# A change to a kernel

A Trainium2 kernel in raw Bass. Each change is traced through the code before it is run; then its result is given, and at the end why.

## The inputs

From the reference program:

~~~python
kernel_name = 'mk_adaln_d1_jaxref_r4_47b42b'
~~~

The reference program's inputs, by name, type and shape:

~~~text
L0_attn_input_: float32 [4, 512, 512]
L0_attn_in_proj_w: float32 [3136, 512]
L0_attn_conv1d_weight: float32 [2048, 1, 4]
L0_attn_conv1d_bias: float32 [2048]
L0_attn_z_bias: float32 [1024]
L0_attn_D: float32 [64]
L0_attn_out_proj_w: float32 [512, 1024]
L0_ffn_weight: float32 [512, 512]
L0_ffn_bias: float32 [512]
L0_c: float32 [4, 512]
L0_wmod: float32 [512, 3072]
~~~

## The kernel

This version passes the check below. Parts that the changes do not touch are left out, as marked.

~~~python
from contextlib import ExitStack
import concourse.bass as bass
from concourse import mybir
F32 = mybir.dt.float32
F32R = mybir.dt.float32r
ALU = mybir.AluOpType
ACT = mybir.ActivationFunctionType
P = 128
NB, L, D = 4, 512, 512
DI, NG, NS, NH = 1024, 8, 64, 64
HD = DI // NH
HG = NH // NG
KC = D // P
Q = 128
NC = L // Q
GP = NG // 2
NT = 6
KS = 4
BIG = 16384.0
DT_MAX = 87.0
EPS = 1e-5
# ... lines 22 to 38 left out
def wait(eng, sem, count):
    if not isinstance(count, int) or count > 0:
        eng.wait_ge(sem, count)
class Shared:
    pass
def adaln_kernel(nc, x, w_in, conv_w, conv_b, z_bias, d_skip, w_out, w_ffn, b_ffn, cond, w_mod, out):
    with ExitStack() as ctx:
        s = Shared()
        def sb(name, shape, dt=F32):
            return ctx.enter_context(nc.sbuf_tensor(name, shape, dt))
        s.bank = [ctx.enter_context(nc.psum_tensor(f"bank{i}", [P, 512], F32)) for i in range(8)]
        s.ident = sb("ident", [P, P])
        s.tri = sb("tri", [P, P])
        s.mod_t = sb("mod_t", [P, 4, KC, NB])
        s.y_d = nc.dram_tensor("y_scratch", (NG * P, NB * L), F32).ap()
        s.ea_d = nc.dram_tensor("ea_scratch", (NB * NH, L), F32).ap()
        s.dd_d = nc.dram_tensor("dd_scratch", (NB * NH, L), F32).ap()
        s.a_d = nc.dram_tensor("a_scratch", (2, NB * NH, L), F32).ap()
        s.na_d = nc.dram_tensor("na_scratch", (2, NB * NH, L), F32).ap()
        s.cd_d = nc.dram_tensor("cd_scratch", (NH, NB * NC), F32).ap()
        s.g_d = nc.dram_tensor("gate_scratch", (2, NB, D), F32).ap()
        with ExitStack() as main_ctx:
            def sbm(name, shape, dt=F32):
                return main_ctx.enter_context(nc.sbuf_tensor(name, shape, dt))
            s.h_hi = sbm("h_hi", [P, NB, KC, L], F32R)
            s.h_lo = sbm("h_lo", [P, NB, KC, L], F32R)
            s.w_hi = sbm("w_hi", [P, NT, KC, P], F32R)
            s.w_lo = sbm("w_lo", [P, NT, KC, P], F32R)
            s.R = sbm("R", [R_ALL, 2, 2, HG * Q], F32R)
            s.Lm = sbm("Lm", [R_ALL, 2, 2, Q], F32R)
            s.wend = sbm("wend", [P, GP, NB, NC, 2 * HG])
            s.gpc = sbm("gpc", [P, GP, 4 * (KS + 1) + 2])
            prologue(nc, s, x, w_in, conv_w, conv_b, z_bias, d_skip, cond, w_mod)
            main_part(nc, s, w_in)
        tail_part(nc, s, x, w_out, w_ffn, b_ffn, out)
def tile_rows(gp, t):
    if t < 2:
        return (2 * gp + t) * P
    if t < 4:
        return gp * P + (DI if t == 2 else DI + NG * NS)
    return (2 * gp + t - 4) * P + DI + 2 * NG * NS
def prologue(nc, s, x, w_in, conv_w, conv_b, z_bias, d_skip, cond, w_mod):
    with ExitStack() as ctx:
        def sb(name, shape, dt=F32):
# ... lines 83 to 106 stand in the diff
        sc_ready, sct_pe, sct_ready = sem("sc_ready"), sem("sct_pe"), sem("sct_ready")
# ... lines 108 to 237 stand in the diff
                dve.bn_stats(st[:, i % 2, :], xt[:, i % 4, :]).then_inc(ln_bn, 1)
                dve.wait_ge(ln_bn, i + 1)
                if i >= 2:
                    dve.wait_ge(ln_rs, i - 1)
                    dve.wait_ge(ln_n, i - 1)
                dve.bn_aggr(mv[:, i % 2, :], st[:, i % 2, :]).then_inc(ln_st, 1)
            def normalize(i):
                dve.wait_ge(ln_rs, i + 1)
                if i >= 2:
# ... lines 247 to 328 stand in the diff
            dve.tensor_scalar(rabs[:, 1, :], rabs[:, 1, :], 0.25, None, ALU.max).then_inc(gate_v, 1)
# ... lines 330 to 460 stand in the diff
    with ExitStack() as ctx:
        def sb(name, shape, dt=F32):
            return ctx.enter_context(nc.sbuf_tensor("m_" + name, shape, dt))
        def sem(name):
            return ctx.enter_context(nc.semaphore("m_" + name))
        wraw = sb("wraw", [P, 2, D])
        wst = sb("wst", [P, 2, 2 * P])
        gcs = sb("gcs", [P, 22])
        cd = sb("cd", [P, GP, HG, NB * NC])
        cv, th = sb("cv", [P, 2, L]), sb("th", [P, 2, L])
        xs, gate = sb("xs", [P, 2, 2, L]), sb("gate", [P, 2, 2, L])
        Bt = sb("Bt", [P, 2, L])
        Ct = sb("Ct", [P, 2, 2, L])
        ea, dd = sb("ea", [P, 2, 2, L]), sb("dd", [P, 2, 2, L])
        E, M = sb("E", [P, 4, 4 * Q]), sb("M", [P, 4, 4 * Q])
        Gm = sb("Gm", [P, 2, Q])
        Xp = sb("Xp", [P, 2, 2 * HG, 32])
        Xw = sb("Xw", [P, 2, HG * HD])
        BTs = sb("BTs", [P, P])
        S, S1 = sb("S", [P, HG * HD]), sb("S1", [P, HG * HD])
        y1 = sb("y1", [P, 2, 2, L])
        t1 = sb("t1", [P, 2, L])
        A, DB, YB, GB, SB = s.bank[0:2], s.bank[2:4], s.bank[4:6], s.bank[6], s.bank[7]
        cd_ready, zeroed, gcs_ready = sem("cd_ready"), sem("zeroed"), sem("gcs_ready")
        rl_ready, eb_ready, wraw_ready = ([sem(f"{n}{i}") for i in range(2)] for n in ("rl_ready", "eb_ready", "wraw_ready"))
        in_done, lin_done, tap_done, conv_done, tanh_done, silu_done = (
            sem(n) for n in ("in_done", "lin_done", "tap_done", "conv_done", "tanh_done", "silu_done"))
        d_done, exp_done, prep_done, gm_done, m_done, yd_done = (
            sem(n) for n in ("d_done", "exp_done", "prep_done", "gm_done", "m_done", "yd_done"))
        bt_done, bt_read, xp_done, xw_done, st_done, s_part, s_new, yo_done = (
            sem(n) for n in ("bt_done", "bt_read", "xp_done", "xw_done", "st_done", "s_part", "s_new", "yo_done"))
        yo_scaled, y1_done, t1_done, t2_done, y_out, y_stored = (
            sem(n) for n in ("yo_scaled", "y1_done", "t1_done", "t2_done", "y_out", "y_stored"))
        w_pe, w_copied, w_hi_done, w_lo_done = sem("w_pe"), sem("w_copied"), sem("w_hi_done"), sem("w_lo_done")
        block = ctx.enter_context(nc.Block())
        def run(eng, step):
            for b in range(4):
# ... lines 498 to 512 left out
        def _(sp):
            a_v = s.a_d.rearrange("r (b g q h) t -> r b g q h t", b=NB, g=GP, q=2)
# ... lines 515 to 519 left out
            def load_decays(st, c):
                for h in range(HG):
                    sp.dma_start(s.R[R_POS + h:R_ALL:HG, c % 2, :, h * Q:(h + 1) * Q].bitcast(F32),
                                 a_v[:, st.b, st.gp, :, h, tok(c)]).then_inc(rl_ready[c % 2], 16)
# ... lines 524 to 532 left out
            def load_weights(gp, t):
                for_pair = w_rows(gp, t)
                sp.dma_start(wraw[:, t % 2, :], for_pair).then_inc(wraw_ready[t % 2], 16)
# ... lines 536 to 574 left out
        def _(pe):
# ... lines 576 to 589 left out
            def decays(st, c, sl):
                q, hh = sl // 2, sl % 2
                if sl == 0:
                    pe.wait_ge(rl_ready[c % 2], st.n(2 * 160, (c // 2 + 1) * 160))
                wait(pe, exp_done, st.n(16, 4 * c + sl - 1))
                pe.matmul(DB[sl % 2][:, :], s.Lm[:, c % 2, q, :], s.R[:, c % 2, q, hh * 512:(hh + 1) * 512],
                          start=True, stop=True).then_inc(d_done, 1)
# ... lines 597 to 607 left out
            def weights(gp, n):
                t, hh = n // 2, n % 2
# ... lines 610 to 670 left out
        def _(act):
            def linear(st, t):
# ... lines 673 to 676 left out
                scale, bias = (gcs[:, o + KS - 1:o + KS], gcs[:, o + KS:o + KS + 1]) if t < 4 else (1.0, gcs[:, 16 + t:17 + t])
# ... lines 678 to 842 left out
        def _(pool):
# ... lines 844 to 864 left out
            def split(gp, n):
                w = slice(2 * (n % 2), 2 * (n % 2) + 2)
                src = wst[:, n % 2, :].rearrange("p (k r) -> p k r", k=2)
                pool.wait_ge(w_copied, gp * 12 + n + 1)
                pool.tensor_tensor(s.w_lo[:, n // 2, w, :], src, s.w_hi[:, n // 2, w, :].bitcast(F32),
                                   ALU.subtract).then_inc(w_lo_done, 1)
# ... lines 871 to 891 left out
def tail_part(nc, s, x, w_out, w_ffn, b_ffn, out):
    with ExitStack() as ctx:
        def sb(name, shape, dt=F32):
            return ctx.enter_context(nc.sbuf_tensor("t_" + name, shape, dt))
        def sem(name):
            return ctx.enter_context(nc.semaphore("t_" + name))
# ... lines 898 to 903 left out
        half, eps = sb("half", [P, 1]), sb("eps", [P, 1])
        wo_raw, wf_raw = sb("wo_raw", [P, 2, DI]), sb("wf_raw", [P, 2, D])
        alpha, bias = sb("alpha", [P, D]), sb("bias", [P, D])
# ... lines 907 to 910 left out
        xt, x2 = sb("xt", [P, TT, D]), sb("x2", [P, TT, D])
        att, xn = sb("att", [P, 2, D]), sb("xn", [P, 2, D])
        st_, mv, rstd = sb("st", [P, 2, 6]), sb("mv", [P, 2, 2]), sb("rstd", [P, 2, 2])
        hf = sb("hf", [P, 2, KC, P])
        h_hi, h_lo = sb("h_hi", [P, 2, KC, P], F32R), sb("h_lo", [P, 2, KC, P], F32R)
        f1, o = sb("f1", [P, 2, D]), sb("o", [P, 2, D])
        OB, TB, FB, WB = s.bank[0:2], s.bank[2:4], s.bank[4:6], s.bank[6:8]
        d_wo, d_wf, d_y, d_x, d_out = (
            [sem(f"{n}{i}") for i in range(m)] for n, m in (("d_wo", 2), ("d_wf", 2), ("d_y", 4), ("d_x", 4), ("d_out", 2)))
        d_g, konst = sem("d_g"), sem("konst")
        w_pe, w_act, w_dve, sg_half = sem("w_pe"), sem("w_act"), sem("w_dve"), sem("sg_half")
# ... lines 922 to 986 left out
            def split(st):
                act.wait_ge(d_y[st.b], st.gp * 16 + 16)
                wait(act, op_done, st.n(1, -1))
                act.activation(y_hi[:, st.b % 2, :, :], yt[:, st.b, :, :], ACT.Copy).then_inc(yhi_done, 1)
# ... lines 991 to 1018 left out
            def split(st):
                pool.wait_ge(yhi_done, st.n(1, 1))
                pool.tensor_tensor(y_lo[:, st.b % 2, :, :], yt[:, st.b, :, :], y_hi[:, st.b % 2, :, :].bitcast(F32),
                                   ALU.subtract).then_inc(ylo_done, 1)
# ... lines 1023 to 1060 left out
            def normalize(st):
                dve.wait_ge(rs_done, st.n(1, 1))
                wait(dve, tr_done, st.n(1, -1))
                dve.tensor_scalar(xn[:, st.b % 2, :], x2[:, st.b, :], mv[:, st.b % 2, 0:1], rstd[:, st.b % 2, 1:2],
                                  ALU.subtract, ALU.mult).then_inc(xn_done, 1)
            def split(st):
                dve.wait_ge(hf_done, st.n(1, 1))
                wait(dve, ffn_done, st.n(1, -1))
                dve.tensor_copy(h_hi[:, st.b % 2, :, :], hf[:, st.b % 2, :, :]).then_inc(hhi_done, 1)
                dve.wait_ge(hhi_done, st.n(1, 1))
                dve.tensor_tensor(h_lo[:, st.b % 2, :, :], hf[:, st.b % 2, :, :], h_hi[:, st.b % 2, :, :].bitcast(F32),
                                  ALU.subtract).then_inc(hlo_done, 1)
# ... lines 1073 to 1121 left out
            def turn(st):
                i = st.b % 2
                pe.wait_ge(xn_done, st.n(1, 1))
                wait(pe, hf_done, st.n(1, -1))
                for k in range(KC):
                    ins = pe.transpose(TB[i][:, k * P:(k + 1) * P], xn[:, i, k * P:(k + 1) * P], s.ident[:, :])
                ins.then_inc(tr_done, 1)
# ... lines 1129 to 1188 left out
~~~

## The check

Each version is built for the chip and then run in the instruction-level simulator with its race detector on. The run must end, and the outputs must be finite and agree with the reference within bounds. A version can fail by a data race, a semaphore race, a deadlock, NaN or inf, wrong values, a read of memory that it has not written, or a refusal by the build. The simulator fills memory that was never written with NaN and refuses most reads of bytes that still belong to an earlier tile.

## Change 1, to the kernel above

~~~diff
--- before.py
+++ after.py
@@ -83,24 +83,23 @@
             return ctx.enter_context(nc.sbuf_tensor("p_" + name, shape, dt))
         def sem(name):
             return ctx.enter_context(nc.semaphore("p_" + name))
-        c4, th4, sc4 = sb("c4", [NB, D]), sb("th4", [NB, D]), sb("sc4", [NB, D])
         scT = sb("scT", [P, KC, NB])
         wm = sb("wm", [P, 2, KC, D])
         xt, xn = sb("xt", [P, 4, D]), sb("xn", [P, 2, D])
         st, mv, rstd = sb("st", [P, 2, 6]), sb("mv", [P, 2, 2]), sb("rstd", [P, 2, 2])
-        half = sb("half", [P, 1])
+        half, minus_one = sb("half", [P, 1]), sb("minus_one", [P, 1])
         hf = sb("hf", [P, 2, L])
         stage = sb("stage", [R_ALL, HG * Q])
         lstage = sb("lstage", [R_ALL, Q])
-        wa_raw = sb("wa_raw", [NH, D])
         wa_hi, wa_lo = sb("wa_hi", [P, KC, 192], F32R), sb("wa_lo", [P, KC, 192], F32R)
-        wraw = sb("wraw", [P, 2, D])
+        wraw, wst = sb("wraw", [P, 2, D]), sb("wst", [P, 2, 2 * P])
         rows, rabs, rsg = sb("rows", [NB, 2, D]), sb("rabs", [NB, 2, D]), sb("rsg", [NB, 2, D])
+        c4, th4, sc4 = rsg[:, 0, :], rabs[:, 0, :], rabs[:, 1, :]
         chunk_on = sb("chunk_on", [P, L])
-        dcol = sb("dcol", [P, 1])
-        r, e, den, sv, tt, pl, dt, tmp = [sb(f"a{i}", [P, L]) for i in range(8)]
-        ahi = sb("ahi", [P, L], F32R)
-        cde = sb("cde", [P, NC])
+        dcol, dhalf = sb("dcol", [P, 1]), sb("dhalf", [P, 1])
+        R_, E_, DEN, SV, TT_, PL, DT, TMP = [sb(f"a{i}", [P, 2, L]) for i in range(8)]
+        cde = sb("cde", [P, 2, NC])
+        wa_raw = TMP[0:NH, 0, :]
         d_c, d_wa, d_small, d_scr, d_gate = sem("d_c"), sem("d_wa"), sem("d_small"), sem("d_scr"), sem("d_gate")
         d_x, d_wm, d_w = [sem(f"d_x{i}") for i in range(4)], [sem(f"d_wm{i}") for i in range(2)], [sem(f"d_w{i}") for i in range(2)]
         konst, kcopy = sem("konst"), sem("kcopy")
@@ -108,130 +107,159 @@
         th_ready, mod_pe, mod_ready = sem("th_ready"), sem("mod_pe"), sem("mod_ready")
         gate_abs, gate_v, gate_ready = sem("gate_abs"), sem("gate_v"), sem("gate_ready")
         ln_bn, ln_st, ln_eps, ln_rs, ln_n = sem("ln_bn"), sem("ln_st"), sem("ln_eps"), sem("ln_rs"), sem("ln_n")
-        t_pe, h_act, h_hi, h_lo = sem("t_pe"), sem("h_act"), sem("h_hi"), sem("h_lo")
-        wa_pe, wa_act, wa_dve = sem("wa_pe"), sem("wa_act"), sem("wa_dve")
-        wt_pe, w_act, w_dve = sem("wt_pe"), sem("w_act"), sem("w_dve")
-        a_pe, a_act, a_v, we_pe, we_ev = sem("a_pe"), sem("a_act"), sem("a_v"), sem("we_pe"), sem("we_ev")
-        N_SMALL = 2 * 16 + GP + 2
-        A_DD, A_SUM, A_PARTS, A_END, A_EA, A_ALL = 23, 25, 29, 30, 31, 31
+        t_pe, h_hi, h_act = sem("t_pe"), sem("h_hi"), sem("h_act")
+        h_lo = [sem("h_lo_pool"), sem("h_lo_dve")]
+        wa_pe, wa_act, wa_dve, dh_ready = sem("wa_pe"), sem("wa_act"), sem("wa_dve"), sem("dh_ready")
+        wt_pe, w_act, w_pool = sem("wt_pe"), sem("w_act"), sem("w_pool")
+        a_pe, a_act, a_v, a_pool, we_pe, we_ev = sem("a_pe"), sem("a_act"), sem("a_v"), sem("a_pool"), sem("we_pe"), sem("we_ev")
+        N_SMALL = 10 + 2
+        A_DT, A_SUM, A_END, A_DD, A_LO, A_ALL = 14, 16, 17, 18, 19, 19
+        B_ABS, B_EXP, B_HI, B_EA, B_CD, B_WE, B_NEG, B_ALL = 1, 2, 3, 4, 5, 6, 7, 7
         SEC = [1, 0, 4, 3, 2, 5]
-        MOD_BANK = [6, 7, 0, 1]
+        MOD, DTB, GATE, WB, WE = (s.bank[6], s.bank[2]), s.bank[0:2], s.bank[3:5], s.bank[5:7], (s.bank[7], s.bank[0])
         block = ctx.enter_context(nc.Block())
         @block.sync
         def _(sp):
-            sp.dma_start(c4[:, :], cond).then_inc(d_c, 16)
             wmv = w_mod.rearrange("(k p) n -> p k n", p=P)
             xv = x.rearrange("b (t p) d -> (b t) p d", p=P)
-            sp.dma_start(xt[:, 0, :], xv[0]).then_inc(d_x[0], 16)
-            for n in range(2):
-                sp.dma_start(wm[:, n, :, :], wmv[:, :, SEC[n] * D:(SEC[n] + 1) * D]).then_inc(d_wm[n], 16)
-            for i in range(1, 4):
-                sp.dma_start(xt[:, i, :], xv[i]).then_inc(d_x[i], 16)
-            sp.dma_start(wa_raw[:, :], w_in[2 * DI + 2 * NG * NS:, :]).then_inc(d_wa, 16)
+            def load_x(i):
+                if i >= 4:
+                    sp.wait_ge(ln_n, i - 3)
+                sp.dma_start(xt[:, i % 4, :], xv[i]).then_inc(d_x[i % 4], 16)
+            def load_section(n):
+                if n >= 2:
+                    sp.wait_ge(mod_pe, n - 1)
+                sp.dma_start(wm[:, n % 2, :, :], wmv[:, :, SEC[n] * D:(SEC[n] + 1) * D]).then_inc(d_wm[n % 2], 16)
+            def load_weights(t):
+                if t >= 2:
+                    sp.wait_ge(wt_pe, 2 * (t - 2) + 2)
+                sp.dma_start(wraw[:, t % 2, :], w_in[tile_rows(0, t):tile_rows(0, t) + P, :]).then_inc(d_w[t % 2], 16)
+            sp.dma_start(c4, cond).then_inc(d_c, 16)
+            load_section(0)
+            load_x(0)
+            load_x(1)
+            load_section(1)
+            load_x(2)
+            load_x(3)
+            sp.dma_start(wa_raw, w_in[2 * DI + 2 * NG * NS:, :]).then_inc(d_wa, 16)
             for i in range(4, 16):
-                sp.wait_ge(ln_n, i - 3)
-                sp.dma_start(xt[:, i % 4, :], xv[i]).then_inc(d_x[i % 4], 16)
-            for n in range(2, 4):
-                sp.wait_ge(mod_pe, n - 1)
-                sp.dma_start(wm[:, n % 2, :, :], wmv[:, :, SEC[n] * D:(SEC[n] + 1) * D]).then_inc(d_wm[n % 2], 16)
-            for t in range(2):
-                sp.dma_start(wraw[:, t, :], w_in[tile_rows(0, t):tile_rows(0, t) + P, :]).then_inc(d_w[t], 16)
+                load_x(i)
+            load_weights(0)
+            load_weights(1)
+            for n in range(2, 6):
+                load_section(n)
+            for t in range(2, NT):
+                load_weights(t)
             for pb in range(2):
                 rows2 = slice(pb * P, pb * P + P)
-                n0 = A_ALL * pb
-                sp.wait_ge(a_v, n0 + A_DD)
-                sp.dma_start(s.dd_d[rows2, :], den[:, :]).then_inc(d_scr, 16)
-                sp.wait_ge(a_v, n0 + A_PARTS)
-                sp.dma_start(s.a_d[0, rows2, :], ahi[:, :].bitcast(F32)).then_inc(d_scr, 16)
-                sp.dma_start(s.a_d[1, rows2, :], sv[:, :]).then_inc(d_scr, 16)
-                sp.dma_start(s.na_d[0, rows2, :], r[:, :]).then_inc(d_scr, 16)
-                sp.dma_start(s.na_d[1, rows2, :], dt[:, :]).then_inc(d_scr, 16)
-                sp.wait_ge(a_v, n0 + A_EA)
-                sp.dma_start(s.ea_d[rows2, :], tt[:, :]).then_inc(d_scr, 16)
-                sp.wait_ge(a_act, 5 * pb + 5)
+                sp.wait_ge(a_v, A_ALL * pb + A_DD)
+                sp.dma_start(s.dd_d[rows2, :], DEN[:, pb, :]).then_inc(d_scr, 16)
+                sp.wait_ge(a_v, A_ALL * pb + A_LO)
+                sp.dma_start(s.a_d[0, rows2, :], E_[:, pb, :]).then_inc(d_scr, 16)
+                sp.dma_start(s.a_d[1, rows2, :], SV[:, pb, :]).then_inc(d_scr, 16)
+                sp.wait_ge(a_act, B_ALL * pb + B_NEG)
+                sp.dma_start(s.na_d[0, rows2, :], R_[:, pb, :]).then_inc(d_scr, 16)
+                sp.wait_ge(a_pool, 4 * pb + 4)
+                sp.dma_start(s.na_d[1, rows2, :], DT[:, pb, :]).then_inc(d_scr, 16)
+                sp.dma_start(s.ea_d[rows2, :], TT_[:, pb, :]).then_inc(d_scr, 16)
                 for q in range(2):
                     b = 2 * pb + q
                     with nc.allow_non_contiguous_dma(reason="a few decays per head"):
-                        sp.dma_start(s.cd_d[:, b * NC:(b + 1) * NC], cde[64 * q:64 * q + 64, :]).then_inc(d_scr, 16)
-            for n in range(4, 6):
-                sp.wait_ge(mod_pe, n - 1)
-                sp.dma_start(wm[:, n % 2, :, :], wmv[:, :, SEC[n] * D:(SEC[n] + 1) * D]).then_inc(d_wm[n % 2], 16)
-            for t in range(2, NT):
-                sp.wait_ge(wt_pe, 2 * (t - 2) + 2)
-                sp.dma_start(wraw[:, t % 2, :], w_in[tile_rows(0, t):tile_rows(0, t) + P, :]).then_inc(d_w[t % 2], 16)
+                        sp.dma_start(s.cd_d[:, b * NC:(b + 1) * NC], cde[64 * q:64 * q + 64, pb, :]).then_inc(d_scr, 16)
             sp.wait_ge(gate_ready, 2)
             sp.dma_start(s.g_d.rearrange("g b d -> b g d"), rows[:, :, :]).then_inc(d_gate, 16)
             sp.wait_ge(d_scr, 16 * 16)
             sp.wait_ge(d_gate, 16)
         @block.gpsimd
         def _(pool):
+            pool.memset(half[:, :], -0.5)
+            pool.memset(minus_one[:, :], -1.0).then_inc(konst, 1)
+            pool.wait_ge(konst, 1)
             pool.memset(s.ident[:, :], 0.0).then_inc(konst, 1)
-            pool.wait_ge(konst, 1)
-            pool.memset(s.tri[:, :], 0.125).then_inc(konst, 1)
             pool.wait_ge(konst, 2)
-            pool.memset(stage[:, :], 0.0).then_inc(konst, 1)
-            pool.wait_ge(konst, 3)
-            pool.memset(lstage[0:64, :], 0.0).then_inc(konst, 1)
-            pool.wait_ge(konst, 4)
-            pool.memset(lstage[64:96, :], 1.0).then_inc(konst, 1)
-            pool.wait_ge(konst, 5)
-            pool.memset(half[:, :], -0.5).then_inc(konst, 1)
-            pool.wait_ge(konst, 6)
-            pool.memset(chunk_on[:, :], 1.0).then_inc(konst, 1)
-            pool.wait_ge(konst, 7)
             pool.affine_select(out=s.ident[:, :], in_=s.ident[:, :], compare_op=ALU.not_equal, fill=1.0,
                                base=0, pattern=[[-1, P]], channel_multiplier=1).then_inc(konst, 1)
-            pool.wait_ge(konst, 8)
-            pool.affine_select(out=s.tri[:, :], in_=s.tri[:, :], compare_op=ALU.is_ge, fill=0.0,
-                               base=0, pattern=[[1, P]], channel_multiplier=-1).then_inc(konst, 1)
-            mrow = stage[0:64, :].rearrange("p (h s) -> p h s", h=HG)
-            pool.wait_ge(konst, 9)
-            pool.affine_select(out=mrow, in_=mrow, compare_op=ALU.is_ge, fill=-BIG,
-                               base=0, pattern=[[0, HG], [1, Q]], channel_multiplier=-2).then_inc(konst, 1)
-            lrow = lstage[0:64, :].rearrange("p (z r) -> p z r", r=2)
-            pool.wait_ge(konst, 10)
-            pool.affine_select(out=lrow, in_=lrow, compare_op=ALU.not_equal, fill=1.0,
-                               base=0, pattern=[[-1, Q // 2], [0, 2]], channel_multiplier=1).then_inc(konst, 1)
-            drow = stage[64:80, :].rearrange("p (h s) -> p h s", h=HG)
-            pool.wait_ge(konst, 11)
-            pool.affine_select(out=drow, in_=drow, compare_op=ALU.not_equal, fill=1.0,
-                               base=0, pattern=[[-1, HG], [0, Q]], channel_multiplier=1).then_inc(konst, 1)
-            pool.wait_ge(konst, 12)
-            pool.affine_select(out=drow, in_=drow, compare_op=ALU.not_equal, fill=1.0,
-                               base=-HG, pattern=[[-1, HG], [0, Q]], channel_multiplier=1).then_inc(konst, 1)
-            cmv = chunk_on[:, :].rearrange("p (c q) -> p c q", q=Q)
-            pool.wait_ge(konst, 13)
-            pool.affine_select(out=cmv, in_=cmv, compare_op=ALU.not_equal, fill=0.0,
-                               base=0, pattern=[[0, NC], [1, Q]], channel_multiplier=0).then_inc(konst, 1)
-            pool.wait_ge(konst, 14)
+            pool.wait_ge(konst, 3)
             pool.memset(wa_hi[:, :, :].bitcast(F32), 0.0).then_inc(konst, 1)
-            pool.wait_ge(konst, 15)
+            pool.wait_ge(konst, 4)
             pool.memset(wa_lo[:, :, :].bitcast(F32), 0.0).then_inc(konst, 1)
-            for i in range(16):
-                pool.wait_ge(ln_st, i + 1)
-                if i >= 2:
-                    pool.wait_ge(ln_n, i - 1)
-                pool.tensor_scalar(rstd[:, i % 2, 0:1], mv[:, i % 2, 1:2], EPS, None, ALU.add).then_inc(ln_eps, 1)
-                pool.wait_ge(ln_eps, i + 1)
-                pool.tensor_tensor(rstd[:, i % 2, 1:2], rstd[:, i % 2, 0:1], half[:, :], ALU.pow).then_inc(ln_rs, 1)
+            def low_part(n):
+                b, k = n // KC, n % KC
+                pool.wait_ge(h_act, n + 1)
+                pool.tensor_tensor(s.h_lo[:, b, k, :], hf[:, n % 2, :], s.h_hi[:, b, k, :].bitcast(F32),
+                                   ALU.subtract).then_inc(h_lo[0], 1)
+            def decay_constants():
+                pool.memset(s.tri[:, :], 0.125).then_inc(konst, 1)
+                pool.wait_ge(konst, 6)
+                pool.memset(stage[:, :], 0.0).then_inc(konst, 1)
+                pool.wait_ge(konst, 7)
+                pool.memset(lstage[0:64, :], 0.0).then_inc(konst, 1)
+                pool.wait_ge(konst, 8)
+                pool.memset(lstage[64:96, :], 1.0).then_inc(konst, 1)
+                pool.wait_ge(konst, 9)
+                pool.memset(chunk_on[:, :], 1.0).then_inc(konst, 1)
+                pool.wait_ge(konst, 10)
+                pool.affine_select(out=s.tri[:, :], in_=s.tri[:, :], compare_op=ALU.is_ge, fill=0.0,
+                                   base=0, pattern=[[1, P]], channel_multiplier=-1).then_inc(konst, 1)
+                mrow = stage[0:64, :].rearrange("p (h s) -> p h s", h=HG)
+                pool.wait_ge(konst, 11)
+                pool.affine_select(out=mrow, in_=mrow, compare_op=ALU.is_ge, fill=-BIG,
+                                   base=0, pattern=[[0, HG], [1, Q]], channel_multiplier=-2).then_inc(konst, 1)
+                lrow = lstage[0:64, :].rearrange("p (z r) -> p z r", r=2)
+                pool.wait_ge(konst, 12)
+                pool.affine_select(out=lrow, in_=lrow, compare_op=ALU.not_equal, fill=1.0,
+                                   base=0, pattern=[[-1, Q // 2], [0, 2]], channel_multiplier=1).then_inc(konst, 1)
+                drow = stage[64:80, :].rearrange("p (h s) -> p h s", h=HG)
+                pool.wait_ge(konst, 13)
+                pool.affine_select(out=drow, in_=drow, compare_op=ALU.not_equal, fill=1.0,
+                                   base=0, pattern=[[-1, HG], [0, Q]], channel_multiplier=1).then_inc(konst, 1)
+                pool.wait_ge(konst, 14)
+                pool.affine_select(out=drow, in_=drow, compare_op=ALU.not_equal, fill=1.0,
+                                   base=-HG, pattern=[[-1, HG], [0, Q]], channel_multiplier=1).then_inc(konst, 1)
+                cmv = chunk_on[:, :].rearrange("p (c q) -> p c q", q=Q)
+                pool.wait_ge(konst, 15)
+                pool.affine_select(out=cmv, in_=cmv, compare_op=ALU.not_equal, fill=0.0,
+                                   base=0, pattern=[[0, NC], [1, Q]], channel_multiplier=0).then_inc(konst, 1)
+            for i in range(16 + 5):
+                if i < 16:
+                    pool.wait_ge(ln_st, i + 1)
+                    if i >= 2:
+                        pool.wait_ge(ln_n, i - 1)
+                    pool.tensor_scalar(rstd[:, i % 2, 0:1], mv[:, i % 2, 1:2], EPS, None, ALU.add).then_inc(ln_eps, 1)
+                    pool.wait_ge(ln_eps, i + 1)
+                    pool.tensor_tensor(rstd[:, i % 2, 1:2], rstd[:, i % 2, 0:1], half[:, :], ALU.pow).then_inc(ln_rs, 1)
+                if i >= 5 and i % 2 == 1:
+                    low_part(i - 5)
+            pool.wait_ge(konst, 5)
+            decay_constants()
+            for n in range(2 * NT):
+                t, w = n // 2, slice(2 * (n % 2), 2 * (n % 2) + 2)
+                pool.wait_ge(w_act, n + 1)
+                pool.tensor_tensor(s.w_lo[:, t, w, :], wst[:, n % 2, :].rearrange("p (k r) -> p k r", k=2),
+                                   s.w_hi[:, t, w, :].bitcast(F32), ALU.subtract).then_inc(w_pool, 1)
+            for pb in range(2):
+                for n, (x_in, x_out, ready) in enumerate(((DEN, TMP, 2), (DT, DEN, A_DT))):
+                    pool.wait_ge(a_v, A_ALL * pb + ready)
+                    pool.tensor_tensor(x_out[:, pb, :], x_in[:, pb, :], minus_one[:, 0:1].broadcast_to([P, L]),
+                                       ALU.pow).then_inc(a_pool, 1)
+                pool.wait_ge(a_act, B_ALL * pb + B_EA)
+                pool.tensor_scalar(TT_[:, pb, :], TT_[:, pb, :], 0.125, None, ALU.mult).then_inc(a_pool, 1)
+                pool.wait_ge(a_v, A_ALL * pb + A_LO)
+                pool.tensor_scalar(DT[:, pb, :], SV[:, pb, :], -1.0, None, ALU.mult).then_inc(a_pool, 1)
             pool.wait_ge(d_small, 16 * N_SMALL)
         @block.vector
         def _(dve):
             dve.wait_ge(d_c, 16)
             dve.wait_ge(th_ready, 1)
-            dve.scalar_tensor_tensor(out=sc4[:, :], in0=th4[:, :], scalar=1.0, in1=c4[:, :],
+            dve.scalar_tensor_tensor(out=sc4, in0=th4, scalar=1.0, in1=c4,
                                      op0=ALU.add, op1=ALU.mult).then_inc(sc_ready, 1)
             dve.wait_ge(sct_pe, 1)
             dve.tensor_scalar(scT[:, :, :], s.bank[4][:, 0:KC * NB].rearrange("p (k b) -> p k b", k=KC),
                               0.5, None, ALU.mult).then_inc(sct_ready, 1)
-            dve.wait_ge(konst, 16)
-            for i in range(4):
-                dve.tensor_copy(s.R[:, i // 2, i % 2, :], stage[:, :]).then_inc(kcopy, 1)
-                dve.tensor_copy(s.Lm[:, i // 2, i % 2, :], lstage[:, :]).then_inc(kcopy, 1)
             def modulation(n):
-                dve.wait_ge(mod_pe, n + 1)
+                dve.wait_ge(mod_pe, n // 2 * 2 + 2)
                 dve.tensor_scalar(s.mod_t[:, n, :, :],
-                                  s.bank[MOD_BANK[n]][:, 0:KC * NB].rearrange("p (k b) -> p k b", k=KC),
+                                  MOD[n // 2][:, n * KC * NB:(n + 1) * KC * NB].rearrange("p (k b) -> p k b", k=KC),
                                   1.0 - n % 2, None, ALU.add).then_inc(mod_ready, 1)
             def statistics(i):
                 dve.wait_ge(d_x[i % 4], 16 * (i // 4 + 1))
@@ -247,82 +275,65 @@
                     dve.wait_ge(t_pe, i - 1)
                 dve.tensor_scalar(xn[:, i % 2, :], xt[:, i % 4, :], mv[:, i % 2, 0:1], rstd[:, i % 2, 1:2],
                                   ALU.subtract, ALU.mult).then_inc(ln_n, 1)
-            def split(b, k):
-                n = b * KC + k
+            def low_part(n):
+                b, k = n // KC, n % KC
                 dve.wait_ge(h_act, n + 1)
-                dve.tensor_copy(s.h_hi[:, b, k, :], hf[:, n % 2, :]).then_inc(h_hi, 1)
-                dve.wait_ge(h_hi, n + 1)
                 dve.tensor_tensor(s.h_lo[:, b, k, :], hf[:, n % 2, :], s.h_hi[:, b, k, :].bitcast(F32),
-                                  ALU.subtract).then_inc(h_lo, 1)
+                                  ALU.subtract).then_inc(h_lo[1], 1)
             statistics(0)
-            modulation(0)
-            modulation(1)
-            for i in range(16):
+            for i in range(16 + 5):
                 if i < 15:
                     statistics(i + 1)
-                normalize(i)
+                if i >= 5 and i % 2 == 0:
+                    low_part(i - 5)
+                if i < 16:
+                    normalize(i)
                 if i == 3:
+                    modulation(0)
+                    modulation(1)
                     dve.wait_ge(wa_act, 1)
                     dve.tensor_tensor(wa_lo[:, :, 64:128], s.bank[5][:, 0:KC * NH].rearrange("p (k h) -> p k h", k=KC),
                                       wa_hi[:, :, 64:128].bitcast(F32), ALU.subtract).then_inc(wa_dve, 1)
-                if i % 4 == 3:
-                    for k in range(KC):
-                        split(i // 4, k)
+            dve.wait_ge(d_small, 16 * N_SMALL)
+            dve.tensor_scalar(dhalf[:, :], dcol[:, :], 0.5, None, ALU.mult).then_inc(dh_ready, 1)
             count = [0]
             def link(ins):
                 count[0] += 1
                 ins.then_inc(a_v, 1)
                 dve.wait_ge(a_v, count[0])
             for pb in range(2):
+                r, e, den, sv, tt, pl, dt, tmp = (t[:, pb, :] for t in (R_, E_, DEN, SV, TT_, PL, DT, TMP))
                 dve.wait_ge(a_pe, pb + 1)
-                if pb:
-                    dve.wait_ge(d_scr, 16 * 8)
-                    dve.wait_ge(a_act, 5)
-                link(dve.tensor_scalar(r[:, :], s.bank[4 + pb][:, :], 0.0, None, ALU.max))
-                dve.wait_ge(a_act, 5 * pb + 2)
-                link(dve.tensor_scalar(den[:, :], e[:, :], 2.0, None, ALU.add))
-                link(dve.reciprocal(tmp[:, :], den[:, :]))
-                link(dve.tensor_tensor(sv[:, :], e[:, :], tmp[:, :], ALU.mult))
-                link(dve.tensor_tensor(tt[:, :], sv[:, :], sv[:, :], ALU.mult))
-                link(dve.tensor_scalar(pl[:, :], tt[:, :], 1.0 / 17, 1.0 / 15, ALU.mult, ALU.add))
-                for k in (13, 11, 9, 7, 5, 3):
-                    link(dve.tensor_tensor(pl[:, :], pl[:, :], tt[:, :], ALU.mult))
-                    link(dve.tensor_scalar(pl[:, :], pl[:, :], 1.0 / k, None, ALU.add))
-                link(dve.tensor_tensor(pl[:, :], pl[:, :], tt[:, :], ALU.mult))
-                link(dve.scalar_tensor_tensor(out=pl[:, :], in0=pl[:, :], scalar=1.0, in1=sv[:, :],
-                                              op0=ALU.add, op1=ALU.mult))
-                link(dve.scalar_tensor_tensor(out=dt[:, :], in0=pl[:, :], scalar=2.0, in1=r[:, :],
-                                              op0=ALU.mult, op1=ALU.add))
-                link(dve.reciprocal(den[:, :], dt[:, :]))
-                dve.wait_ge(d_small, 16 * N_SMALL)
-                link(dve.tensor_scalar(den[:, :], den[:, :], dcol[:, 0:1], 0.5, ALU.mult, ALU.mult))
-                assert count[0] == A_ALL * pb + A_DD
-                link(dve.tensor_scalar(tmp[:, :], dt[:, :], DT_MAX, -1.0, ALU.min, ALU.mult))
-                link(dve.tensor_tensor_scan(out=pl[:, :], data0=chunk_on[:, :], data1=tmp[:, :], initial=0.0,
+                link(dve.tensor_scalar(r, DTB[pb][:, :], 0.0, None, ALU.max))
+                dve.wait_ge(a_act, B_ALL * pb + B_EXP)
+                link(dve.tensor_scalar(den, e, 2.0, None, ALU.add))
+                dve.wait_ge(a_pool, 4 * pb + 1)
+                link(dve.tensor_tensor(sv, e, TMP[:, pb, :], ALU.mult))
+                link(dve.tensor_tensor(tt, sv, sv, ALU.mult))
+                link(dve.tensor_scalar(pl, tt, 1.0 / 17, None, ALU.mult))
+                for k in (15, 13, 11, 9, 7, 5, 3):
+                    link(dve.scalar_tensor_tensor(out=pl, in0=pl, scalar=1.0 / k, in1=tt, op0=ALU.add, op1=ALU.mult))
+                link(dve.scalar_tensor_tensor(out=pl, in0=pl, scalar=1.0, in1=sv, op0=ALU.add, op1=ALU.mult))
+                link(dve.scalar_tensor_tensor(out=dt, in0=pl, scalar=2.0, in1=r, op0=ALU.mult, op1=ALU.add))
+                link(dve.tensor_scalar(tmp, dt, DT_MAX, -1.0, ALU.min, ALU.mult))
+                dve.wait_ge(konst, 16)
+                link(dve.tensor_tensor_scan(out=pl, data0=chunk_on[:, :], data1=tmp, initial=0.0,
                                             op0=ALU.mult, op1=ALU.add))
-                link(dve.tensor_copy(ahi[:, :], pl[:, :]))
-                link(dve.tensor_tensor(sv[:, :], pl[:, :], ahi[:, :].bitcast(F32), ALU.subtract))
-                link(dve.tensor_scalar(r[:, :], ahi[:, :].bitcast(F32), -1.0, None, ALU.mult))
-                link(dve.tensor_scalar(dt[:, :], sv[:, :], -1.0, None, ALU.mult))
-                assert count[0] == A_ALL * pb + A_PARTS
-                plv = pl[:, :].rearrange("p (c q) -> p c q", q=Q)
-                link(dve.tensor_tensor(tmp[:, :].rearrange("p (c q) -> p c q", q=Q),
+                assert count[0] == A_ALL * pb + A_SUM
+                plv = pl.rearrange("p (c q) -> p c q", q=Q)
+                link(dve.tensor_tensor(tmp.rearrange("p (c q) -> p c q", q=Q),
                                        plv[:, :, Q - 1:Q].broadcast_to([P, NC, Q]), plv, ALU.subtract))
-                dve.wait_ge(a_act, 5 * pb + 3)
-                link(dve.tensor_scalar(tt[:, :], tt[:, :], 0.125, None, ALU.mult))
-                assert count[0] == A_ALL * pb + A_EA
-                dve.wait_ge(we_pe, pb + 1)
-                for c in range(NC):
-                    for q in range(2):
-                        ins = dve.tensor_copy(
-                            s.wend[:, :, 2 * pb + q, c, :],
-                            s.bank[7 - pb][:, c * P + q * 64:c * P + q * 64 + 64].rearrange("p (g h) -> p g h", g=GP))
-                    ins.then_inc(we_ev, 1)
+                dve.wait_ge(dh_ready, 1)
+                dve.wait_ge(a_pool, 4 * pb + 2)
+                link(dve.tensor_scalar(den, den, dhalf[:, 0:1], None, ALU.mult))
+                dve.wait_ge(a_act, B_ALL * pb + B_HI)
+                link(dve.tensor_tensor(sv, pl, e, ALU.subtract))
+                assert count[0] == A_ALL * pb + A_LO
             modulation(2)
             modulation(3)
             dve.wait_ge(gate_abs, 2)
             for n in range(2):
-                dve.tensor_scalar(rsg[:, n, :], s.bank[2 + n][0:NB, :], 0.0, 2.0, ALU.is_ge, ALU.mult).then_inc(gate_v, 1)
+                dve.tensor_scalar(rsg[:, n, :], GATE[n][0:NB, :], 0.0, 2.0, ALU.is_ge, ALU.mult).then_inc(gate_v, 1)
             dve.wait_ge(gate_v, 2)
             dve.tensor_scalar(rsg[:, :, :], rsg[:, :, :], -1.0, None, ALU.add).then_inc(gate_v, 1)
             dve.tensor_scalar(rabs[:, 0, :], rabs[:, 0, :], 0.25, 0.5, ALU.max, ALU.mult).then_inc(gate_v, 1)
@@ -330,131 +341,165 @@
             dve.wait_ge(gate_v, 5)
             for n in range(2):
                 dve.tensor_tensor(rows[:, n, :], rsg[:, n, :], rabs[:, n, :], ALU.mult).then_inc(gate_ready, 1)
-            for n in range(2 * NT):
-                t, hh = n // 2, n % 2
-                dve.wait_ge(w_act, n + 1)
-                dve.tensor_tensor(s.w_lo[:, t, 2 * hh:2 * hh + 2, :],
-                                  s.bank[hh][:, 0:2 * P].rearrange("p (k r) -> p k r", k=2),
-                                  s.w_hi[:, t, 2 * hh:2 * hh + 2, :].bitcast(F32), ALU.subtract).then_inc(w_dve, 1)
         @block.scalar
         def _(act):
-            cwv = conv_w.rearrange("(t p) o k -> p t (o k)", p=P)
-            cbv = conv_b.rearrange("(t p) -> p t", p=P)
-            zbv = z_bias.rearrange("(t p) -> p t", p=P)
+            cwv = conv_w.rearrange("(g p) o k -> p g (o k)", p=P)
+            cbv = conv_b.rearrange("(g p o) -> p g o", p=P, o=1)
+            zbv = z_bias.rearrange("(g p o) -> p g o", p=P, o=1)
             dv = d_skip.rearrange("(h o) -> h o", o=1)
             act.wait_ge(d_c, 16)
-            act.activation(th4[:, :], c4[:, :], ACT.Tanh, scale=0.5).then_inc(th_ready, 1)
+            act.activation(th4, c4, ACT.Tanh, scale=0.5).then_inc(th_ready, 1)
             with nc.allow_non_contiguous_dma(reason="small vectors laid out by partition"):
-                for g in range(GP):
-                    for t in range(4):
-                        n, o = tile_rows(g, t) // P, t * (KS + 1)
-                        act.dma_start(s.gpc[:, g, o:o + KS], cwv[:, n, :]).then_inc(d_small, 16)
-                        act.dma_start(s.gpc[:, g, o + KS:o + KS + 1], cbv[:, n:n + 1]).then_inc(d_small, 16)
-                    act.dma_start(s.gpc[:, g, 20:22], zbv[:, 2 * g:2 * g + 2]).then_inc(d_small, 16)
+                for t in range(4):
+                    n = slice(t, 8, 2) if t < 2 else slice(4 * t, 4 * t + 4)
+                    o = t * (KS + 1)
+                    act.dma_start(s.gpc[:, :, o:o + KS], cwv[:, n, :]).then_inc(d_small, 16)
+                    act.dma_start(s.gpc[:, :, o + KS:o + KS + 1], cbv[:, n, :]).then_inc(d_small, 16)
+                for t in range(2):
+                    act.dma_start(s.gpc[:, :, 20 + t:21 + t], zbv[:, t:8:2, :]).then_inc(d_small, 16)
                 act.dma_start(dcol[0:64, :], dv).then_inc(d_small, 16)
                 act.dma_start(dcol[64:128, :], dv).then_inc(d_small, 16)
-            act.wait_ge(konst, 16)
+            act.wait_ge(konst, 5)
             act.wait_ge(wa_pe, 1)
             act.activation(wa_hi[:, :, 64:128], s.bank[5][:, 0:KC * NH].rearrange("p (k h) -> p k h", k=KC),
                            ACT.Copy).then_inc(wa_act, 1)
             act.wait_ge(mod_ready, 2)
-            for n in range(NB * KC):
+            def make_h(n):
                 b, k = n // KC, n % KC
                 act.wait_ge(t_pe, 4 * b + 4)
+                scale, bias = s.mod_t[:, 0, k, b:b + 1], s.mod_t[:, 1, k, b:b + 1]
+                act.activation(s.h_hi[:, b, k, :], s.bank[4 * (b % 2) + k][:, :], ACT.Identity, scale=scale, bias=bias).then_inc(h_hi, 1)
                 if n >= 2:
-                    act.wait_ge(h_lo, n - 1)
-                act.activation(hf[:, n % 2, :], s.bank[k][:, :], ACT.Identity, scale=s.mod_t[:, 0, k, b:b + 1],
-                               bias=s.mod_t[:, 1, k, b:b + 1]).then_inc(h_act, 1)
-            for pb in range(2):
-                n0 = A_ALL * pb
-                act.wait_ge(a_v, n0 + 1)
-                act.activation(e[:, :], s.bank[4 + pb][:, :], ACT.Abs).then_inc(a_act, 1)
-                act.wait_ge(a_act, 5 * pb + 1)
-                act.activation(e[:, :], e[:, :], ACT.Exp, scale=-1.0).then_inc(a_act, 1)
-                act.wait_ge(a_v, n0 + A_SUM)
-                act.activation(tt[:, :], pl[:, :], ACT.Exp).then_inc(a_act, 1)
-                act.wait_ge(a_v, n0 + A_END)
-                act.activation(tmp[:, :], tmp[:, :], ACT.Exp).then_inc(a_act, 1)
-                act.activation(cde[:, :], pl[:, :].rearrange("p (c q) -> p c q", q=Q)[:, :, Q - 1], ACT.Exp)\
+                    act.wait_ge(h_lo[n % 2], n // 2)
+                act.activation(hf[:, n % 2, :], s.bank[4 * (b % 2) + k][:, :], ACT.Identity, scale=scale, bias=bias).then_inc(h_act, 1)
+            def softplus_inputs(pb):
+                act.wait_ge(a_v, A_ALL * pb + 1)
+                act.activation(E_[:, pb, :], DTB[pb][:, :], ACT.Abs).then_inc(a_act, 1)
+                act.wait_ge(a_act, B_ALL * pb + B_ABS)
+                act.activation(E_[:, pb, :], E_[:, pb, :], ACT.Exp, scale=-1.0).then_inc(a_act, 1)
+            def decays(pb):
+                act.wait_ge(a_v, A_ALL * pb + A_SUM)
+                act.activation(E_[:, pb, :].bitcast(F32R), PL[:, pb, :], ACT.Copy).then_inc(a_act, 1)
+                act.activation(TT_[:, pb, :], PL[:, pb, :], ACT.Exp).then_inc(a_act, 1)
+                act.activation(cde[:, pb, :], PL[:, pb, :].rearrange("p (c q) -> p c q", q=Q)[:, :, Q - 1], ACT.Exp)\
                    .then_inc(a_act, 1)
-            for n in range(2):
-                act.wait_ge(mod_pe, 5 + n)
-                act.activation(rabs[:, n, :], s.bank[2 + n][0:NB, :], ACT.Abs).then_inc(gate_abs, 1)
-            for n in range(2 * NT):
+                act.wait_ge(a_v, A_ALL * pb + A_END)
+                act.activation(TMP[:, pb, :], TMP[:, pb, :], ACT.Exp).then_inc(a_act, 1)
+                act.wait_ge(a_act, B_ALL * pb + B_HI)
+                act.activation(R_[:, pb, :], E_[:, pb, :], ACT.Copy, scale=-1.0).then_inc(a_act, 1)
+            def end_decays(pb):
+                act.wait_ge(we_pe, pb + 1)
+                for c in range(NC):
+                    act.activation(s.wend[:, :, 2 * pb:2 * pb + 2, c, :],
+                                   WE[pb][:, c * P:(c + 1) * P].rearrange("p (q g h) -> p g q h", q=2, g=GP),
+                                   ACT.Copy).then_inc(we_ev, 1)
+            def weights(n):
                 t, hh = n // 2, n % 2
                 act.wait_ge(wt_pe, n + 1)
                 act.activation(s.w_hi[:, t, 2 * hh:2 * hh + 2, :],
-                               s.bank[hh][:, 0:2 * P].rearrange("p (k r) -> p k r", k=2), ACT.Copy).then_inc(w_act, 1)
+                               WB[hh][:, 0:2 * P].rearrange("p (k r) -> p k r", k=2), ACT.Copy)
+                if n >= 2:
+                    act.wait_ge(w_pool, n - 1)
+                act.activation(wst[:, hh, :], WB[hh][:, 0:2 * P], ACT.Copy).then_inc(w_act, 1)
+            for n in range(16):
+                make_h(n)
+            softplus_inputs(0)
+            act.wait_ge(konst, 16)
+            for i in range(4):
+                act.activation(s.R[:, i // 2, i % 2, :], stage[:, :], ACT.Copy).then_inc(kcopy, 1)
+                act.activation(s.Lm[:, i // 2, i % 2, :], lstage[:, :], ACT.Copy).then_inc(kcopy, 1)
+            softplus_inputs(1)
+            for n in range(2 * NT):
+                weights(n)
+            decays(0)
+            end_decays(0)
+            decays(1)
+            end_decays(1)
+            for n in range(2):
+                act.wait_ge(mod_pe, 5 + n)
+                act.activation(rabs[:, n, :], GATE[n][0:NB, :], ACT.Abs).then_inc(gate_abs, 1)
         @block.tensor
         def _(pe):
             pe.wait_ge(sc_ready, 1)
-            pe.wait_ge(konst, 8)
+            pe.wait_ge(konst, 3)
             for k in range(KC):
                 ins = pe.transpose(s.bank[4][:, k * NB:(k + 1) * NB], sc4[:, k * P:(k + 1) * P], s.ident[0:NB, 0:NB])
             ins.then_inc(sct_pe, 1)
             def section(n):
                 pe.wait_ge(d_wm[n % 2], 16 * (n // 2 + 1))
+                if n >= 2:
+                    pe.wait_ge(mod_ready, 2)
                 for m in range(KC):
                     for k in range(KC):
-                        ins = pe.matmul(s.bank[MOD_BANK[n]][:, m * NB:(m + 1) * NB],
+                        ins = pe.matmul(MOD[n // 2][:, (n * KC + m) * NB:(n * KC + m + 1) * NB],
                                         wm[:, n % 2, k, m * P:(m + 1) * P], scT[:, k, :],
                                         start=(k == 0), stop=(k == KC - 1))
                 ins.then_inc(mod_pe, 1)
-            pe.wait_ge(sct_ready, 1)
-            section(0)
-            section(1)
+            def turn(i):
+                b = i // 4
+                pe.wait_ge(ln_n, i + 1)
+                if i == 4:
+                    pe.wait_ge(mod_ready, 2)
+                    pe.wait_ge(wa_dve, 1)
+                if b >= 2 and i % 4 == 0:
+                    pe.wait_ge(h_act, 4 * (b - 1))
+                for k in range(KC):
+                    ins = pe.transpose(s.bank[4 * (b % 2) + k][:, (i % 4) * P:(i % 4 + 1) * P], xn[:, i % 2, k * P:(k + 1) * P],
+                                       s.ident[:, :])
+                ins.then_inc(t_pe, 1)
+            def dt_inputs(pb):
+                pe.wait_ge(wa_dve, 1)
+                for i in range(2):
+                    pe.wait_ge(h_lo[i], 4 * pb + 4)
+                n = 0
+                for q in range(2):
+                    b, w = 2 * pb + q, slice(64 - 64 * q, 192 - 64 * q)
+                    for k in range(KC):
+                        for wt, h in ((wa_hi, s.h_hi), (wa_hi, s.h_lo), (wa_lo, s.h_hi)):
+                            ins = pe.matmul(DTB[pb][:, :], wt[:, k, w], h[:, b, k, :],
+                                            start=(n == 0), stop=(n == 23))
+                            n += 1
+                ins.then_inc(a_pe, 1)
+            def end_decays(pb):
+                pe.wait_ge(a_act, B_ALL * pb + B_WE)
+                for c in range(NC):
+                    ins = pe.transpose(WE[pb][:, c * P:(c + 1) * P], TMP[:, pb, c * P:(c + 1) * P], s.ident[:, :])
+                ins.then_inc(we_pe, 1)
             pe.wait_ge(d_wa, 16)
             for k in range(KC):
                 ins = pe.transpose(s.bank[5][:, k * NH:(k + 1) * NH], wa_raw[:, k * P:(k + 1) * P],
                                    s.ident[0:NH, 0:NH])
             ins.then_inc(wa_pe, 1)
-            for i in range(16):
-                b = i // 4
-                pe.wait_ge(ln_n, i + 1)
-                if b and i % 4 == 0:
-                    pe.wait_ge(h_act, 4 * b)
-                for k in range(KC):
-                    ins = pe.transpose(s.bank[k][:, (i % 4) * P:(i % 4 + 1) * P], xn[:, i % 2, k * P:(k + 1) * P],
-                                       s.ident[:, :])
-                ins.then_inc(t_pe, 1)
-            for pb in range(2):
-                pe.wait_ge(wa_dve, 1)
-                pe.wait_ge(h_lo, 8 * pb + 8)
-                n = 0
-                for q in range(2):
-                    b, w = 2 * pb + q, slice(64 - 64 * q, 192 - 64 * q)
-                    for k in range(KC):
-                        for wt, h in ((wa_hi, s.h_hi), (wa_hi, s.h_lo), (wa_lo, s.h_hi)):
-                            ins = pe.matmul(s.bank[4 + pb][:, :], wt[:, k, w], h[:, b, k, :],
-                                            start=(n == 0), stop=(n == 23))
-                            n += 1
-                ins.then_inc(a_pe, 1)
-            pe.wait_ge(h_act, 16)
+            for i in range(4):
+                turn(i)
+            pe.wait_ge(sct_ready, 1)
+            section(0)
+            section(1)
+            for i in range(4, 16):
+                turn(i)
+            pe.wait_ge(h_act, 12)
+            dt_inputs(0)
             section(2)
             section(3)
-            pe.wait_ge(mod_ready, 2)
-            for pb in range(2):
-                pe.wait_ge(a_act, 5 * pb + 4)
-                for c in range(NC):
-                    ins = pe.transpose(s.bank[7 - pb][:, c * P:(c + 1) * P], tmp[:, c * P:(c + 1) * P], s.ident[:, :])
-                ins.then_inc(we_pe, 1)
+            dt_inputs(1)
+            pe.wait_ge(h_act, 16)
             for n in range(2):
                 pe.wait_ge(d_wm[n], 48)
                 for k in range(KC):
-                    ins = pe.matmul(s.bank[2 + n][0:NB, :], scT[:, k, :], wm[:, n, k, :],
+                    ins = pe.matmul(GATE[n][0:NB, :], scT[:, k, :], wm[:, n, k, :],
                                     start=(k == 0), stop=(k == KC - 1))
                 ins.then_inc(mod_pe, 1)
             for n in range(2 * NT):
                 t, hh = n // 2, n % 2
                 pe.wait_ge(d_w[t % 2], 16 * (t // 2 + 1))
-                if n == 0:
-                    pe.wait_ge(mod_ready, 4)
                 if n >= 2:
-                    pe.wait_ge(w_dve, n - 1)
+                    pe.wait_ge(w_act, n - 1)
                 for k in range(2):
-                    ins = pe.transpose(s.bank[hh][:, k * P:(k + 1) * P],
+                    ins = pe.transpose(WB[hh][:, k * P:(k + 1) * P],
                                        wraw[:, t % 2, (2 * hh + k) * P:(2 * hh + k + 1) * P], s.ident[:, :])
                 ins.then_inc(wt_pe, 1)
+            for pb in range(2):
+                end_decays(pb)
 def halves_before(b, k):
     return sum(slot < 16 * (b - 2) + k for slot in W_SLOT)
 def main_part(nc, s, w_in):
~~~

### Trace

1. Diff inventory, in order.
- Buffers: `c4, th4, sc4` become views of `rsg`/`rabs`. `wa_raw` becomes `TMP[0:NH, 0, :]`. `wst`, `minus_one`, `dhalf` are new. The eight scratch tiles and `cde` gain an axis of 2 for `pb`; `ahi` goes.
- Semaphores and constants: `h_lo` becomes a pair; `a_pool`, `w_pool`, `dh_ready` are new; A_* marks are redefined and B_* marks are new; banks are reassigned and named MOD, DTB, GATE, WB, WE.
- SP: loads regrouped; stores wait on `a_v`, `a_act`, `a_pool`.
- Pool: constants moved, even `low_part`s, `w_lo`, two pow operations, TT_ scaling, DT negation.
- Vector: odd `low_part`s, a 19-link chain per `pb`, gate part.
- Scalar: `h_hi` and `hf`, softplus inputs, R/Lm copies, weights, decays, wend, gates.
- PE: `turn`, sections, `dt_inputs`, gates, weights, `end_decays`.

2. Space. Outer tiles: 1280 B (ident, tri, mod_t) plus 112992 B (h, w, R, Lm, wend, gpc) = 114272 B. Prologue: wm 16384, xt 8192, xn 4096, hf 4096, stage 4096, lstage 512, wa pair 6144, wraw 4096, wst 2048, rows/rabs/rsg 12288, chunk_on 2048, eight tiles 32768, small ones 192, giving 96960 B. The sum is 211232 B, under about 208 KiB by about 1,600 B. The unchanged main part holds 97880 B over the same outer tiles, so it is larger still. Space closes.

3. Do the aliases collide? `sc4` is last read by the PE transposes before `sct_pe`; `rabs` is rewritten only after `mod_pe` 5, which follows `sct_ready`. `wa_raw` is read before `wa_pe`; `TMP` is next written by Pool after `a_v` 2, and Vector passed `wa_act` before that. Both are ordered.

4. Constants. Pool: `minus_one` gives konst 1, ident memset 2, select 3, wa_hi 4, wa_lo 5. PE waits 3, Scalar 5. `half` carries no increment, yet its memset stands before the `minus_one` memset, whose konst 1 Pool waits for, so that wait covers `half` too and the later pow reads finished bytes. `decay_constants` adds 11, reaching 16, the value the Scalar and Vector waits name.

5. Layer norm and h. Scalar `make_h(2)` waits `h_lo[0] >= 1`, given by Pool at i=5; `make_h(3)` waits `h_lo[1] >= 1`, given by Vector at i=6. At i=5 Pool needs `h_act` 1, hence turns 0 to 3 and `mod_ready` 2, both produced by Vector's i=3 and PE's sections 0 and 1. At the last trip, i=20, n=15 needs `t_pe` 16, after normalize(15). No cycle arises here.

6. Banks. Turns of batch 0 use banks 0 to 3. Batch 1 uses 4 to 7, after `mod_ready` 2 and `wa_dve` 1 release 5 and 6; bank 4 is released through `sct_ready`, awaited before section(0). Batch 2 waits `h_act` 4, batch 3 waits 8. `dt_inputs(0)` in bank 0 waits `h_act` 12, which also covers section 2 in bank 2. Gates in 3 and 4 and WB in 5 and 6 follow `h_act` 16. Nothing overlaps.

7. The Vector chain counts: r 1, den 2, sv 3, tt 4, pl 5, seven Horner links 6 to 12, then 13, dt 14, tmp 15, scan 16, end difference 17, den 18, sv 19. The asserts and A_* marks agree. The rewritten series, starting from tt/17 and applying (pl + 1/k)·tt for k = 15 to 3, equals the old polynomial.

8. The Scalar order is the remaining place. After `softplus_inputs(0)`, `a_act` is 2. Then come R and Lm copies, then:
`softplus_inputs(1)`
`for n in range(2 * NT):`
`weights(n)`
`decays(0)`
Inside, with pb=1, the first line is `act.wait_ge(a_v, A_ALL * pb + 1)`, so `a_v >= 20`. Can Vector reach 20 beforehand? Value 20 is the first link of Vector's second trip, so all 19 links of pb 0 must come first.

9. Vector in pb 0 stops before link 3 at `dve.wait_ge(a_pool, 4 * pb + 1)`, so `a_v` is 2. Pool gives `a_pool` 1 only in its `for pb` loop, which stands after its loop over 2·NT weights. That loop begins with `pool.wait_ge(w_act, n + 1)`. `w_act` is incremented only in Scalar's `weights(n)`, which stands after `softplus_inputs(1)`. The circle is Scalar on Vector, Vector on Pool, Pool on Scalar. `a_v` stays at 2 against a wait for 20.

10. Could another line break the circle? `a_v` is incremented only by `link`, and `a_pool` only in that Pool loop. A second knot stands behind it: before link 19 Vector waits `a_act >= B_HI` = 3, and the third increment comes from `softplus_inputs(1)` itself or later. A third: inside `softplus_inputs(1)` stands `act.wait_ge(a_act, B_ALL * pb + B_ABS)`, which is 8, while Scalar has issued only 3 increments by then. Scalar is the only incrementer of `a_act`, so it would wait on itself. The B_* marks assume 7 increments per `pb` in sequence, which the printed call order does not produce.

11. Does something fail before the stall? By then `a_act` has reached only 2, with waits of 1 and nothing mixed; `h_lo` is split per engine, so each has one incrementer. DMA semaphores are per slot, and `d_small` is awaited at its full total of 12·16, matching 8 + 2 + 2 DMAs. PE can run ahead through `dt_inputs(1)`, the gates and weights n = 0, 1, then waits on `w_act` 1. No unordered access appears on that path.

12. Operands. Pow on Pool with a step-0 second input reads SBUF only; the F32R view of E_ is written by Scalar; PSUM is read by Vector and Scalar alone. Nothing asks for a refusal.

13. Weighing: steps 8 to 10 give a stall certain on every schedule, since the queues are in order and no other increments exist. Nothing earlier competes. The forecast is a run that stops with Scalar at `a_v >= 20`, Vector at `a_pool >= 1` and Pool at `w_act >= 1`.

Verdict before the run: it deadlocks (chance of passing: 2 in 100).

### Result

The version deadlocked.

~~~text
DeadlockException: Deadlock detected!
simulate(): machine quiescent with 45 timeline(s) still parked — deadlock:
  core 0 I-269: parked on SemWait { wait: SyncWait { sync_type: semaphore, id: 139, ant_name: Some("p_w_act"), wait_mode: sem_ge_imm, wait_value: Some(1), wait_reg: None }, receive_overhead_ns: 35 }
  core 0 I-485: parked on SemWait { wait: SyncWait { sync_type: semaphore, id: 144, ant_name: Some("p_a_pool"), wait_mode: sem_ge_imm, wait_value: Some(1), wait_reg: None }, receive_overhead_ns: 7 }
[cut]
~~~

## Trying a fix

Steps 8 to 10 found it. The cut message shows `p_w_act` and `p_a_pool` each parked at 1, the circle's two printed waits. `softplus_inputs(1)` must follow `weights` and `decays(0)`; moving the call also restores seven `a_act` increments per `pb`, which changing a mark alone would not.

~~~diff
--- before.py
+++ after.py
@@ -409,8 +409,8 @@
                 act.activation(s.R[:, i // 2, i % 2, :], stage[:, :], ACT.Copy).then_inc(kcopy, 1)
                 act.activation(s.Lm[:, i // 2, i % 2, :], lstage[:, :], ACT.Copy).then_inc(kcopy, 1)
-            softplus_inputs(1)
             for n in range(2 * NT):
                 weights(n)
             decays(0)
+            softplus_inputs(1)
             end_decays(0)
             decays(1)
~~~

Scalar now runs the weights on PE and Pool progress alone, so Pool reaches `a_pool` 1 and Vector reaches 16. `decays(0)` gives `a_act` 3 to 7, Vector reaches 19 and then 20, and `softplus_inputs(1)` gives 8 and 9. `decays(1)` then gives 10 to 14, as the marks expect. No space or count changes. What remains is a race or wrong value in the later part, which the deadlock hid; recounting found none. Chance of passing: 88 in 100.

The patched version passed the check.

The pass confirms that moving `softplus_inputs(1)` behind `decays(0)` removes the stall and that the race detector found no fault in the tail that the deadlock had hidden; the patched version was not run on a chip. It cures the fault. It gives up the early issue of the `pb` 1 softplus inputs, which now follow all twelve `weights(n)`; the rest of the change stays.

## Why change 1 failed

The deciding rule is from the code: in-order streams cannot end a wait when the increments that it needs stand behind it in the circle.

The starting kernel was protected because Vector took its own reciprocals, and Scalar finished each `pb` before the next and did weights last.

A chip would hang too (not run); the Trainium skill's page on debugging hangs lists unsatisfiable semaphore waits as a cause.

The trace in hindsight. The forecast before the first run was right, and by the real cause: steps 8 and 9 decided it, and step 13 gave the stalled waits that the message prints. The counts hold: 20 in step 8, and 3 and 8 in step 10.

Step 2's sums recount correctly. The printed main tensors add up to 97880 B, `wraw` and `wst` included. With 114272 B outside, that gives 212152 B, under the limit of about 208 KiB that the step used. The prologue's 211232 B is right and the smaller.

The step 7 link counts and step 4's 11 constants recount correctly. Step 11 slips where it says that `a_act` has waits of 1 only: Scalar waits for 1, but Vector's `dve.wait_ge(a_act, B_ALL * pb + B_EXP)` waits for 2. That wait is met, so the verdict stands. The first run settles that the build did not refuse the version, but it stopped before the later part could be judged. The patched version ran that part to its end and passed; neither knot is left in it.

To carry over. When a change moves work between engine queues or reorders calls that wait on or increment semaphores, walk each queue wait by wait and check that no increment a wait needs stands behind a wait that depends on that same wait. Recount marks such as `B_ALL * pb + B_ABS` against the printed call order.
